# A change to a kernel

A Trainium2 kernel in Tile. Each change is traced through the code before it is run; then its result is given, and at the end why.

## The inputs

The reference program's inputs, by name, type and shape:

~~~text
x: float32 [1250, 512]
src: int32 [40000]
dst: int32 [40000]
L0_gnn_W_self: float32 [512, 512]
L0_gnn_W_neigh: float32 [512, 512]
L0_gnn_b: float32 [512]
L0_ffn_Wr_sp: float32 [512, 8]
L0_ffn_br_sp: float32 [8]
L0_ffn_Wr_fq: float32 [512, 8]
L0_ffn_br_fq: float32 [8]
L0_ffn_Ws1: float32 [512, 256]
L0_ffn_bs1: float32 [256]
L0_ffn_Ws2: float32 [256, 512]
L0_ffn_bs2: float32 [512]
L0_ffn_W1_sp: float32 [8, 512, 256]
L0_ffn_b1_sp: float32 [8, 256]
L0_ffn_W2_sp: float32 [8, 256, 512]
L0_ffn_b2_sp: float32 [8, 512]
L0_ffn_W1_fq: float32 [8, 512, 256]
L0_ffn_b1_fq: float32 [8, 256]
L0_ffn_W2_fq: float32 [8, 256, 512]
L0_ffn_b2_fq: float32 [8, 512]
L1_gnn_Wk: float32 [512, 256]
L1_gnn_bk: float32 [256]
L1_gnn_Wq: float32 [512, 256]
L1_gnn_bq: float32 [256]
L1_gnn_Wv: float32 [512, 256]
L1_gnn_bv: float32 [256]
L1_gnn_Wa: float32 [256, 512]
L1_gnn_ba: float32 [512]
L1_gnn_Wf: float32 [512, 512]
L1_gnn_bf: float32 [512]
L1_ffn_W_gate: float32 [512, 8]
L1_ffn_b_gate: float32 [8]
L1_ffn_W_thr: float32 [512, 1]
L1_ffn_b_thr: float32 [1]
L1_ffn_W_exp: float32 [8, 512, 512]
L1_ffn_b_exp: float32 [8, 512]
~~~

## The kernel

This version passes the check below. Parts that the changes do not touch are left out, as marked.

~~~python
from contextlib import ExitStack
import concourse.bass as bass
import concourse.tile as tile
from concourse import mybir
from concourse.bass import ds
from concourse.masks import make_identity
from concourse._compat import with_exitstack
FP = mybir.dt.float32
FR = mybir.dt.float32r
HP = mybir.dt.float16
I32 = mybir.dt.int32
U16 = mybir.dt.uint16
AF = mybir.ActivationFunctionType
OP = mybir.AluOpType
# ... lines 15 to 20 left out
E = 8
# ... lines 22 to 24 left out
TP = 125
NT = N // TP
KD = D // 128
S = 2 * NT
OV = 2 * E
NB = OV + 16 + 2 * E
SE = E - 2
# ... lines 32 to 38 left out
GC = GE // TP
EC = NE // TP
CW = 14
# ... lines 42 to 47 left out
def kernel_body(ctx: ExitStack, tc: tile.TileContext, a: dict, out: bass.AP):
    nc = tc.nc
    PS = bass.MemoryType.PSUM
    const = ctx.enter_context(tc.tile_pool(name="const", bufs=1))
    persist = ctx.enter_context(tc.tile_pool(name="persist", bufs=1))
    dram = ctx.enter_context(tc.tile_pool(name="dram", bufs=1, space=bass.MemoryType.DRAM))
    stage = ctx.enter_context(tc.tile_pool(name="stage", bufs=2))
# ... lines 55 to 60 left out
    def split(hi, lo, src, engine=nc.vector):
        nc.scalar.copy(hi, src)
        return engine.tensor_tensor(lo, src, hi.bitcast(FP), OP.subtract)
    def fill(s, *parts):
        at, shapes = 0, []
        for m in parts:
            k, c = m.shape[0] // 128, m.shape[1]
# ... lines 68 to 74 left out
    def halves(fetched, pool, which=None, first=0, by_pool=False):
        s, shapes = fetched
        r = []
        for q, (at, k, c) in enumerate(shapes):
            if which in (None, q):
                hi, lo = (pool.tile([128, k, c], FR, name=f"{n}{first + q}", tag=f"{n}{first + q}") for n in ("wh", "wl"))
                split(hi, lo, s[:, at:at + k * c].rearrange("p (k c) -> p k c", k=k), nc.gpsimd if by_pool else nc.vector)
# ... lines 82 to 97 left out
    Ysd = dram.tile([SE * XB * 128, D], FP, name="Ysd")
# ... lines 99 to 115 left out
    O = const.tile([TP, NT + 1, 2 * E], HP, name="O")
    nc.gpsimd.memset(O[:, NT, :], 0.0)
# ... lines 118 to 126 left out
    def scales(mv, i=None):
# ... lines 128 to 130 left out
        nc.vector.scalar_tensor_tensor(shift, mv[:, 0:1], -1.0, rstd, op0=OP.mult, op1=OP.mult)
# ... lines 132 to 134 left out
    def normed(i, scales, by_vector=False, pool=None):
        xn = (pool or xnp).tile([TP, D], FP, name="xn")
        if by_vector:
            nc.vector.tensor_scalar(xn, x[:, i, :], scales[0], scales[1], op0=OP.mult, op1=OP.add)
# ... lines 139 to 176 left out
    def routed(i, xt, psum):
# ... lines 178 to 186 left out
        nc.vector.tensor_scalar(lgt[:, q], dif[:, q], 0.0, -float(E), op0=OP.is_equal, op1=OP.mult)
        nc.vector.tensor_tensor(lgt[:, q], lgt[:, q], e_i[:, None, :].to_broadcast(w), OP.add)
        nc.vector.tensor_reduce(gate[:, q], lgt[:, q], AX.X, OP.min)
        nc.vector.tensor_tensor(O[:, i].rearrange("p (s e) -> p s e", s=2), lgt[:, q],
                                gate[:, q, None].to_broadcast(w), OP.is_equal)
# ... lines 192 to 205 left out
    cj = gp.tile([TP, NT * CW, GC], HP, name="cj")
    nc.vector.tensor_copy(cj, ci[:, :, None].to_broadcast([TP, NT * CW, GC]))
    C = gp.tile([126, NT, NC], FR, name="C")
    Js = [gp.tile([TP, NT, W, GC], HP, name=f"J{q}") for q in range(4)]
# ... lines 210 to 218 left out
    with gctx as ph:
        pss = ph.enter_context(tc.tile_pool(name="pss", bufs=4, space=PS))
# ... lines 221 to 254 left out
        nc.vector.tensor_scalar(hi, ids_i[:, 0, :], 1.0 / TP, -0.496, op0=OP.mult, op1=OP.add)
        nc.vector.tensor_scalar(hi, hi, MAGIC, MAGIC, op0=OP.add, op1=OP.subtract)
        lo = pre.tile([NG, GE], FP, name="lo")
        nc.vector.scalar_tensor_tensor(lo, hi, -float(TP), ids_i[:, 0, :], op0=OP.mult, op1=OP.add)
        nc.vector.scalar_tensor_tensor(dl, hi, float(CW), dl, op0=OP.mult, op1=OP.add)
        cells = gp.tile([TP, 2, NG, GC], HP, name="cells")
        for q, t in enumerate((dl, lo)):
# ... lines 262 to 264 left out
            nc.scalar.copy(cells[:, q].rearrange("p g c -> p c g"), pj)
        pre_ctx.close()
        wp = ph.enter_context(tc.tile_pool(name="wp", bufs=2))
# ... lines 268 to 278 left out
        def steps():
            ws = []
            for f in fetched:
                hi, lo = (wp.tile([128, KD, D], FR, name=n, tag=n) for n in ("wh", "wl"))
                for k in range(KD):
                    part = f[0][:, k * D:(k + 1) * D]
                    nc.scalar.copy(hi[:, k, :], part)
# ... lines 286 to 290 left out
            for i in range(NT):
                lhs = ahead
                for q, w in enumerate(ws):
# ... lines 294 to 300 left out
                    else:
                        nc.scalar.copy(x[:, i, :], p[:TP])
# ... lines 303 to 308 left out
        def finish(j, pa, deg):
# ... lines 310 to 315 left out
            nc.vector.scalar_tensor_tensor(x[:, j, :], pa, rdeg, x[:, j, :], op0=OP.mult, op1=OP.add)
# ... lines 317 to 320 left out
        with tc.If(bad_v == 0) as cond:
            with ExitStack() as arm:
                with tc.tile_pool(name="oh", bufs=4) as oh, \
                        tc.tile_pool(name="psc", bufs=4, space=PS) as psc:
# ... lines 325 to 330 left out
                    def merge(g, pc, base):
                        win = C[:TP, :, ds(base, W)]
                        if g % 2 == 0:
                            nc.tensor.matmul(pc, identr[:TP, :TP], win, start=False, stop=True)
                            nc.scalar.copy(win, pc)
# ... lines 336 to 338 left out
                    for g in range(NG):
# ... lines 340 to 346 left out
                        shape = [TP, NT, CW, GC]
                        nc.vector.tensor_tensor(
                            J[:, :, :CW, :], cj.rearrange("p (i d) c -> p i d c", d=CW),
                            cells[:, 0, g, None, None, :].to_broadcast(shape), OP.is_equal)
                        L = oh.tile([TP, TP, GC], HP, name="L")
                        nc.vector.tensor_tensor(
                            L, cj[:, :TP], cells[:, 1, g, None, :].to_broadcast([TP, TP, GC]), OP.is_equal)
# ... lines 354 to 369 left out
                with tc.tile_pool(name="ctp", bufs=2) as ctp, tc.tile_pool(name="psct", bufs=4, space=PS) as psct:
# ... lines 371 to 398 left out
        with cond.Else():
            with ExitStack() as arm:
# ... lines 401 to 418 left out
                for j in range(NT):
                    pc = psc.tile([TP, 3, BANK], FP, name="spc")
                    for c in range(EC):
                        od = oh.tile([TP, TP], HP, name="od")
                        nc.vector.tensor_scalar(od, cols[:, tok(j)], ids[:, 1, c:c + 1], None, op0=OP.is_equal)
                        os_ = flats[c % 2][:, :N]
                        nc.vector.tensor_scalar(os_, cols[:, :N], ids[:, 0, c:c + 1], None, op0=OP.is_equal)
# ... lines 426 to 453 left out
    def stacked_rows(pool, rows, name):
        n = sum(r.shape[0] for r in rows)
        s = xnp.tile([n, D], FP, name="stk", tag="xn")
        at = 0
        for r in rows:
            nc.sync.dma_start(s[at:at + r.shape[0]], r)
            at += r.shape[0]
        t = pool.tile([96, D], FR, name=name)
        nc.vector.memset(t.bitcast(FP), 0.0)
        for q in (0, 64):
            nc.scalar.copy(t[q:q + n], s)
        nc.vector.tensor_tensor(t[32:32 + n], s, t[:n].bitcast(FP), OP.subtract)
        return t
    def stacked_gates(pool, G, n, psum, name):
        t = pool.tile([96, NP], FR, name=name)
        nc.gpsimd.memset(t.bitcast(FP), 0.0)
        for i0 in range(0, NT, 4):
            ni = min(4, NT - i0)
            pt = psum.tile([128, BANK], FP, name="ptg", tag="sm")
            for i in range(ni):
                nc.tensor.transpose(pt[:n, tok(i)], G[:, i0 + i, :], ident[:TP, :TP])
            src, c = pt[:n, :ni * TP], slice(i0 * TP, (i0 + ni) * TP)
            for q in range(2):
                nc.scalar.copy(t[32 * q:32 * q + n, c], src)
# ... lines 478 to 482 left out
    pss = psctx.enter_context(tc.tile_pool(name="bps", bufs=8, space=PS))
    with ExitStack() as ph:
# ... lines 485 to 518 left out
        def second_product(h, w2, dst):
            y = ep.tile([128, 2, D], FP, name="y", tag="y")
            for b in range(2):
# ... lines 522 to 525 left out
                nc.scalar.copy(y[:, b, :], p)
# ... lines 527 to 547 left out
        fp = fr.enter_context(tc.tile_pool(name="fp", bufs=1))
        with tc.high_priority():
# ... lines 550 to 558 left out
            ones, below = (room[:, 256 + 64 * q:256 + 64 * (q + 1)].bitcast(HP)[:, :TP] for q in range(2))
# ... lines 560 to 568 left out
            node = room[:, 680:680 + S // 2].bitcast(HP)
            nc.vector.tensor_copy(node, node_i)
            unit0 = shared_in(0)
            ws1, = halves(f_sh, ep, 0, by_pool=True)
# ... lines 573 to 578 left out
        colsS = fp.tile([TP, 128, S], HP, name="colsS")
        for q in range(4):
            c = slice(q * 32, (q + 1) * 32)
            nc.scalar.copy(colsS[:, c], cols_i[:, c, None].to_broadcast([TP, 32, S]))
        with tc.high_priority():
            O8 = O[:, :NT].rearrange("p i (s e) -> p (i s) e", s=2)
            pr = pss.tile([TP, NT + 1, 2 * E], FP, name="prk", tag="sm")
            nc.tensor.matmul(pr, below, O, start=True, stop=False)
            for i in range(NT):
                nc.tensor.matmul(pr[:, i + 1:], ones, O[:, i:i + 1, :].to_broadcast([TP, NT - i, 2 * E]),
# ... lines 589 to 591 left out
            nc.vector.tensor_tensor(t8, O8, pr[:, :NT].rearrange("p i (s e) -> p (i s) e", s=2), OP.mult)
            nc.vector.tensor_reduce(rank, t8, AX.X, OP.add)
            blk = fp.tile([TP, S], FP, name="blk")
            nc.vector.tensor_scalar(blk, rank, 1.0 / 128, -0.498, op0=OP.mult, op1=OP.add)
            nc.vector.tensor_scalar(blk, blk, MAGIC, MAGIC, op0=OP.add, op1=OP.subtract)
            row = fp.tile([TP, S], HP, name="row")
            nc.vector.scalar_tensor_tensor(row, blk, -128.0, rank, op0=OP.mult, op1=OP.add)
            more = fp.tile([TP, 2 * E], FP, name="more")
            nc.vector.tensor_scalar(more, pr[:, NT], 1.0, 1.0 / 256, op0=OP.max, op1=OP.mult)
# ... lines 601 to 603 left out
            nc.vector.tensor_tensor(tm, tri, more[:, None, :].to_broadcast([TP, 2 * E, 2 * E]), OP.mult)
# ... lines 605 to 607 left out
            nc.vector.tensor_scalar(step[:, 0], cols[:, :2 * E], 2.0, None, op0=OP.mult)
            nc.vector.tensor_scalar(step[:, 0, E:], step[:, 0, E:], 16.0, None, op0=OP.add)
            nc.vector.tensor_tensor(step[:, 1], ends, more, OP.subtract)
            nc.vector.tensor_scalar(step[:, 1], step[:, 1], 2.0, OV - 2.0, op0=OP.mult, op1=OP.add)
            nc.vector.tensor_tensor(step[:, 1], step[:, 1], step[:, 0], OP.subtract)
            first = fp.tile([TP, 2, S], FP, name="first")
            for q in range(2):
                nc.vector.tensor_tensor(
                    t8.rearrange("p (i s) e -> p i (s e)", s=2), O[:, :NT],
                    step[:, q, None, :].to_broadcast([TP, NT, 2 * E]), OP.mult)
                nc.vector.tensor_reduce(first[:, q], t8, AX.X, OP.add)
            far = fp.tile([TP, S], FP, name="far")
            nc.vector.scalar_tensor_tensor(far, blk, 1.5, first[:, 1], op0=OP.is_gt, op1=OP.mult)
            nc.vector.tensor_tensor(blk, blk, first[:, 0], OP.add)
            blkh = fp.tile([TP, S], HP, name="blkh")
            nc.vector.tensor_tensor(blkh, blk, far, OP.add)
            R = fp.tile([TP, 128, S], HP, name="R")
            nc.vector.tensor_tensor(R, colsS, row[:, None, :].to_broadcast([TP, 128, S]), OP.is_equal)
            B = fp.tile([TP, NB, S], HP, name="B")
            nc.vector.tensor_tensor(B, colsS[:, :NB], blkh[:, None, :].to_broadcast([TP, NB, S]), OP.is_equal)
            nc.vector.tensor_tensor(B, B, node[:, None, :].to_broadcast([TP, NB, S]), OP.mult)
# ... lines 629 to 634 left out
        with tc.high_priority(2000):
            pli = pss.tile([128, NB], FP, name="pli", tag="sm")
            for s in range(S):
                nc.tensor.matmul(pli, R[:, :, s], B[:, :, s], start=(s == 0), stop=(s == S - 1))
            nc.vector.tensor_copy(list_i, pli)
# ... lines 640 to 651 left out
        def biases():
            nc.vector.scalar_tensor_tensor(rank, blkh, 128.0, row, op0=OP.mult, op1=OP.add)
# ... lines 654 to 656 left out
            G = fp.tile([TP, NT, 2 * E + 1], FP, name="G")
            nc.vector.memset(G[:, :, 2 * E:], 1.0)
            nc.vector.tensor_tensor(t8, O8, gate[:, :, None].to_broadcast(wideS), OP.mult)
            nc.vector.tensor_copy(G[:, :, :2 * E], t8.rearrange("p (i s) e -> p i (s e)", s=2))
            return (stacked_gates(bp, G, 2 * E + 1, pss, "Gs"),
# ... lines 662 to 672 left out
        def weights(z):
            st = stages[z % 4]
            if order[z] is None:
                return of_any(nc.values_load(regs2[0:1, 1:2], engines=SPe, max_val=2 * E - 1, **why), st)
            return early[z] if z in early else fetch(st, a["W1_all"][order[z]], a["W2_all"][order[z]]), b1[:, order[z] + 1, :]
        def bring(z):
            return weights(z) + (rows_of(list_i[:, block(z):block(z) + 2]),)
        def gather(i):
# ... lines 681 to 684 left out
            nc.vector.scalar_tensor_tensor(x[:, i, :], yg, gate[:, c:c + 1], x[:, i, :], op0=OP.mult, op1=OP.add)
        got = [bring(z) for z in range(3)]
        def first(z):
            xs = turned(got[z][2])
            w1, = halves(got[z][0], ep, 0, by_pool=z == 0)
# ... lines 690 to 699 left out
        ws2, = halves(f_sh, bp, 1, by_pool=True)
# ... lines 701 to 704 left out
        for z in range(n):
# ... lines 706 to 722 left out
            if z == n - 1:
                wqk = halves(f_qk, wq, by_pool=True)
                wv, = halves(f_v, wq, first=2, by_pool=True)
# ... lines 726 to 748 left out
    with ExitStack() as fr:
        f2 = fr.enter_context(tc.tile_pool(name="df2", bufs=3, side="right"))
        fp = fr.enter_context(tc.tile_pool(name="dfp", bufs=1, side="right"))
# ... lines 752 to 762 left out
        def summed(i):
# ... lines 764 to 767 left out
            with tc.issue_after(last[0]) if last else ExitStack():
                nc.vector.scalar_tensor_tensor(x[:, i, :], yg, gate[:, c:c + 1], x[:, i, :], op0=OP.mult, op1=OP.add)
# ... lines 770 to 837 left out
    gc = gctx.enter_context(tc.tile_pool(name="gc", bufs=1, side="right"))
# ... lines 839 to 861 left out
    def score(s):
# ... lines 863 to 878 left out
        nc.vector.scalar_tensor_tensor(ex[:, :, :n], ex[:, :, :n], 3.0e38,
                                       CTs[t, j][:, None, :n].to_broadcast([TP, 2, n]), op0=OP.min, op1=OP.mult)
        return ex
    def weighed(t, pr, po):
# ... lines 883 to 887 left out
        for q in range(2):
# ... lines 889 to 891 left out
            if t < 2:
                nc.scalar.copy(den[m][r, :n], w)
# ... lines 894 to 896 left out
    def shares(t, m):
# ... lines 898 to 903 left out
        if t < 2:
# ... lines 905 to 911 left out
            nc.gpsimd.tensor_tensor(num[m], num[m], den[m], OP.mult)
        else:
            nc.vector.reciprocal(den[m][:, :n], den[m][:, :n])
            nc.vector.tensor_tensor(num[m][:, :n], num[m][:, :n], den[m][:, :n], OP.mult)
        nc.scalar.copy(oT[t][0][:, m, :n], num[m][:, :n])
# ... lines 917 to 949 left out
    def prepared_gates():
# ... lines 951 to 953 left out
        nc.sync.dma_start(s[:, :, E:], a["L1_ffn_W_thr"].rearrange("(k p) e -> p k e", p=128))
        g["w"] = [gc.tile([128, (KD - 1) * E1 + 128], FR, name=f"wg{q}") for q in range(2)]
        for t in g["w"]:
            nc.gpsimd.memset(t[:, KD * E1:].bitcast(FP), 0.0)
        s = s.rearrange("p k e -> p (k e)")
        nc.vector.tensor_copy(g["w"][0][:, :KD * E1], s)
        nc.gpsimd.tensor_tensor(g["w"][1][:, :KD * E1], s, g["w"][0][:, :KD * E1].bitcast(FP), OP.subtract)
        g["b"] = gc.tile([TP, E1], FP, name="bg")
        nc.sync.dma_start(g["b"][:, :E], a["L1_ffn_b_gate"][None, :].to_broadcast([TP, E]))
        nc.sync.dma_start(g["b"][:, E:], a["L1_ffn_b_thr"][None, :].to_broadcast([TP, 1]))
        ints = gc.tile([TP, 128], I32, name="gints")
        nc.gpsimd.iota(ints, pattern=[[1, 128]], base=0, channel_multiplier=0)
        g["cols"] = gc.tile([TP, 128], FP, name="gcols")
        nc.vector.tensor_copy(g["cols"], ints)
        g["colsh"] = gc.tile([TP, 128], HP, name="gcolsh")
        nc.vector.tensor_copy(g["colsh"], ints)
        g["cols1"] = gc.tile([TP, 128], HP, name="gcols1")
        nc.vector.tensor_scalar(g["cols1"], g["cols"], 1.0, None, op0=OP.add)
        nint = gc.tile([TP, NT], I32, name="nint")
        nc.gpsimd.iota(nint, pattern=[[TP, NT]], base=0, channel_multiplier=1)
        g["node"] = gc.tile([TP, NT], HP, name="gnode")
        nc.vector.tensor_copy(g["node"], nint)
        g["ones"], g["below"] = (gc.tile([TP, TP], HP, name=f"g{n}") for n in ("ones", "below"))
        nc.gpsimd.memset(g["ones"], 1.0)
        nc.gpsimd.affine_select(g["below"], g["ones"], pattern=[[1, TP]], compare_op=OP.is_gt, fill=0.0,
                                base=0, channel_multiplier=-1)
        g["tri"] = gc.tile([1, SE, SE], FP, name="gtri")
        nc.gpsimd.memset(g["tri"], 1.0)
        nc.gpsimd.affine_select(g["tri"], g["tri"], pattern=[[1, SE], [-1, SE]], compare_op=OP.is_ge, fill=0.0,
                                base=0, channel_multiplier=0)
        return g
    AHEAD = 3
    ex_pool = lctx.enter_context(tc.tile_pool(name="dex", bufs=5))
    exs = {s: score(s) for s in range(AHEAD)}
    later = []
    for s, (t, pr, j) in enumerate(steps):
        if s == 8:
            f_a = fetch(stage, a["L1_gnn_Wa"])
            f_f = fetch(stage, a["L1_gnn_Wf"])
            todo = [(wa, f_a, k) for k in range(2)] + [(wf, f_f, k) for k in range(KD)]
        if s % 4 == 3 and s > 12 and todo:
            part(*todo.pop(0))
        if s in (40, 45, 50):
            clear((NB - OV) // 4 + (s - 40) // 5)
        if s == 50:
            gs = prepared_gates()
            w_next = [fetch(stage, a["L1_ffn_W_exp"][e]) for e in range(2)]
        if s + AHEAD < len(steps):
            exs[s + AHEAD] = score(s + AHEAD)
        n = THIRDS[t][1]
        if j == 0:
            po = bank("po")
        for q in range(2):
            nc.tensor.matmul(po[q * 64:(q + 1) * 64, :n], V[:, j, pr, q:q + 2, :], exs[s][:, q, :n],
                             start=(j == 0), stop=(j == NT - 1))
        del exs[s]
        if j == NT - 1:
            weighed(t, pr, po)
            if pr % 2:
                shares(t, pr // 2)
            if later:
                for fn, u in later.pop(0):
                    fn(tt, u, bank)
            if pr == 3 and t < 2:
                later = [[]] * t + [[(out_a, f) for f in range(KD)]] + [[(out_f, u), (out_f, u + 1)] for u in (0, 2) if t == 0]
                tt = t
    out_f(1, 0, bank)
    out_f(1, 1, bank)
    lctx.close()
    actx.close()
    xn2d = dram.tile([N, D], FP, name="xn2d")
    with ExitStack() as ph:
        lp = ph.enter_context(tc.tile_pool(name="lp", bufs=1))
        xctx = ExitStack()
        fx = xctx.enter_context(tc.tile_pool(name="fx", bufs=4, side="right"))
        pss = ph.enter_context(tc.tile_pool(name="lps", bufs=8, space=PS))
        xTh, xTl = (lp.tile([128, KD, NP], FR, name=n) for n in ("gxTh", "gxTl"))
        for t in (xTh, xTl):
            nc.gpsimd.memset(t[:, :, N:].bitcast(FP), 0.0)
        W1 = lp.tile([TP, NT, E1], FP, name="W1")
# ... lines 1034 to 1039 stand in the diff
                src = f[0][:, k * D:(k + 1) * D]
                if by_pool:
                    nc.vector.tensor_copy(hi[:, k, :], src)
                    nc.gpsimd.tensor_tensor(lo[:, k, :], src, hi[:, k, :].bitcast(FP), OP.subtract)
                else:
                    split(hi[:, k, :], lo[:, k, :], src)
            return hi, lo
        def turn(i):
            xn = normed(i, (kept[:, i, 0:1], kept[:, i, 1:2]), i % 2, fx)
            nc.sync.dma_start(xn2d[tok(i), :], xn)
            transposed(xTh[:, :, tok(i)], xTl[:, :, tok(i)], xn, pss)
        def logits(t):
            c0, n, ni = THIRDS[t]
            w = COLS[t]
            p = sm(pss, "plg")
            mm3(p[:, :w], [tuple(t[:, k * E1:k * E1 + 128] for t in gs["w"]) for k in range(KD)],
                [(xTh[:, k, c0:c0 + w], xTl[:, k, c0:c0 + w]) for k in range(KD)])
            lg = fx.tile([E1, 500], FP, name="lg", bufs=2)
            nc.scalar.copy(lg[:, :n], p[:E1, :n])
            i0 = c0 // TP
            pl = pss.tile([TP, 4, E1], FP, name="gpl", tag="sm")
            for i in range(ni):
                nc.tensor.transpose(pl[:, i, :], lg[:, tok(i)], ident[:E1, :E1])
            nc.vector.tensor_tensor(W1[:, i0:i0 + ni], pl[:, :ni], gs["b"][:, None].to_broadcast([TP, ni, E1]), OP.add)
        def gating(i0, i1):
            t, n = slice(i0, i1), i1 - i0
            w8 = [TP, n, E]
            g, th = W1[:, t, :E], W1[:, t, E:E + 1]
            mx, den = (lp.tile([TP, NT], FP, name=nm)[:, :n] for nm in (f"gmx{i0}", f"gden{i0}"))
            nc.vector.tensor_reduce(mx, g, AX.X, OP.max)
            nc.vector.tensor_tensor(g, g, mx[:, :, None].to_broadcast(w8), OP.subtract)
            nc.vector.tensor_scalar(th, th, -1.0, None, op0=OP.mult)
            nc.scalar.activation(W1[:, t], W1[:, t], AF.Exp)
            nc.vector.tensor_reduce(den, g, AX.X, OP.add)
            nc.vector.reciprocal(den, den)
            nc.vector.tensor_scalar(th, th, 1.0, None, op0=OP.add)
            nc.vector.reciprocal(th, th)
            nc.vector.tensor_scalar(th, th, 0.25, None, op0=OP.mult)
            gg = G[:, t]
            nc.vector.tensor_tensor(gg, g, den[:, :, None].to_broadcast(w8), OP.mult)
            nc.vector.tensor_tensor(gg, gg, th.to_broadcast(w8), OP.subtract)
            nc.vector.tensor_scalar(gg, gg, 0.0, None, op0=OP.max)
            nc.vector.tensor_scalar(O[:, t], gg[:, :, 1:1 + SE], 0.0, None, op0=OP.is_gt)
            nc.vector.tensor_reduce(den, gg, AX.X, OP.add)
            nc.vector.scalar_tensor_tensor(den, den, 0.0, den, op0=OP.is_equal, op1=OP.add)
            nc.vector.reciprocal(den, den)
            nc.vector.tensor_tensor(gg, gg, den[:, :, None].to_broadcast(w8), OP.mult)
        def free_bank(name):
            return sm(pss, name)
        def dense(e, w, i):
# ... lines 1090 to 1096 stand in the diff
        for f in range(KD):
            out_a(2, f, free_bank)
        turn(2)
        turn(3)
        out_f(1, 2, free_bank)
        out_f(1, 3, free_bank)
        logits(0)
        out_f(2, 0, free_bank)
# ... lines 1105 to 1117 stand in the diff
        q2 = ph.enter_context(tc.tile_pool(name="gq2", bufs=2))
        wp = ph.enter_context(tc.tile_pool(name="lwp", bufs=2))
        shape = [TP, NT, SE]
        pr = pss.tile([TP, NT + 1, SE], FP, name="gprk", tag="sm")
        nc.tensor.matmul(pr, gs["below"], O, start=True, stop=False)
# ... lines 1123 to 1130 stand in the diff
        nc.vector.tensor_scalar(blk, rank, 1.0 / 128, -0.498, op0=OP.mult, op1=OP.add)
# ... lines 1132 to 1139 stand in the diff
        nc.vector.tensor_tensor(B, gs["colsh"][:, None, None, :XB].to_broadcast([TP, NT, SE, XB]),
                                blkh[:, :, :, None].to_broadcast([TP, NT, SE, XB]), OP.is_equal)
        nc.vector.tensor_tensor(B, B, gs["node"][:, :, None, None].to_broadcast([TP, NT, SE, XB]), OP.mult)
# ... lines 1143 to 1157 stand in the diff
        nc.vector.tensor_scalar(first, gs["cols"][:, :SE], XB * 128.0, None, op0=OP.mult)
        place = qp.tile(shape, I32, name="gplace")
        nc.vector.scalar_tensor_tensor(place, slots, 0.0, first[:, None, :].to_broadcast(shape), op0=OP.max, op1=OP.add)
        MAXB = SE * (XB - XS)
        more = qp.tile([1, SE], FP, name="gmore")
        nc.vector.tensor_scalar(more, pr[0:1, NT], XS * 128.0, 1.0 / 128, op0=OP.max, op1=OP.mult)
        nc.vector.tensor_scalar(more, more, 0.496 - XS, MAGIC, op0=OP.add, op1=OP.add)
        nc.vector.tensor_scalar(more, more, MAGIC, None, op0=OP.subtract)
        tm = qp.tile([1, SE, SE], FP, name="gtm")
        nc.vector.tensor_tensor(tm, gs["tri"], more[:, None, :].to_broadcast([1, SE, SE]), OP.mult)
        ends = qp.tile([1, SE], FP, name="gends")
        nc.vector.tensor_reduce(ends, tm, AX.X, OP.add)
        own = qp.tile([1, MAXB, SE], FP, name="gown")
        nc.vector.tensor_tensor(own, ends[:, None, :].to_broadcast([1, MAXB, SE]),
                                gs["cols"][0:1, :MAXB, None].to_broadcast([1, MAXB, SE]), OP.is_le)
        num = qp.tile([1, 1 + 2 * MAXB], FP, name="gnum")
        nc.vector.tensor_copy(num[:, 0:1], ends[:, SE - 1:])
        ex, un = num[:, 1:1 + MAXB], num[:, 1 + MAXB:]
        nc.vector.tensor_reduce(ex, own, AX.X, OP.add)
        nc.vector.tensor_tensor(own, own, more[:, None, :].to_broadcast([1, MAXB, SE]), OP.mult)
        nc.vector.tensor_reduce(un, own, AX.X, OP.add)
        nc.vector.tensor_tensor(un, gs["cols"][0:1, :MAXB], un, OP.subtract)
        nc.vector.scalar_tensor_tensor(un, ex, float(XB), un, op0=OP.mult, op1=OP.add)
        nc.vector.tensor_scalar(un, un, float(XS), SE * XB - 1.0, op0=OP.add, op1=OP.min)
        nc.vector.tensor_scalar(ex, ex, SE - 1.0, None, op0=OP.min)
        regs3 = qp.tile([1, 1 + 2 * MAXB], I32, name="regs3")
        nc.vector.tensor_copy(regs3, num)
        def rows_of(col):
            xg = q2.tile([128, D], FR, name="gxg", tag="gxg", bufs=7)
            nc.gpsimd.indirect_dma_start(xg.bitcast(FP), None, xn2d[:, :], bass.IndirectOffsetOnAxis(ap=col, axis=0))
            return xg
        def turned(xg):
            pt = pss.tile([128, KD, 128], FR, name="gptx", tag="sm")
            for k in range(KD):
                nc.tensor.transpose(pt[:, k, :], xg[:, k * 128:(k + 1) * 128], identr)
            xs = [q2.tile([128, KD, 128], FR, name=f"gxs{q}", tag=f"gxs{q}", bufs=3) for q in range(2)]
            r = split(*xs, pt.bitcast(FP))
            return xs, r
        def product(xs, w, dst):
            p = sm(pss, "pe")
            mm3(p, [(xs[0][:, k, :], xs[1][:, k, :]) for k in range(KD)], [(w[0][:, k, :], w[1][:, k, :]) for k in range(KD)])
            y = q2.tile([128, D], FP, name="gy", tag="gy", bufs=3)
            nc.scalar.copy(y, p)
            nc.sync.dma_start(dst, y)
        def fetched_back(e, i):
            yg = q2.tile([TP, D], FP, name="gyg", tag="gyg", bufs=6)
            nc.gpsimd.indirect_dma_start(yg, None, Ysd[:(e + 1) * XB * 128, :],
                                         bass.IndirectOffsetOnAxis(ap=place[:, i, e:e + 1], axis=0))
            return yg, e, i
        def combine(yg, e, i):
            nc.vector.scalar_tensor_tensor(x[:, i, :], yg, G[:, i, e + 1:e + 2], x[:, i, :], op0=OP.mult, op1=OP.add)
        units = [(e, b) for e in range(SE) for b in range(XS)]
        asked = 0
        def ask(n):
            nonlocal asked
            for e, b in units[asked:asked + n]:
                got.append(rows_of(list_i[:, e * XB + b:e * XB + b + 1]))
            asked += n
        got = []
# ... lines 1217 to 1230 stand in the diff
            ex = nc.values_load(regs3[0:1, ds(k + 1, 1)], engines=[mybir.EngineType.SP], max_val=SE - 1, **why)
            un = nc.values_load(regs3[0:1, ds(k + 1 + MAXB, 1)], engines=[mybir.EngineType.SP, DVE], max_val=SE * XB - 1, **why)
            f = fetch(stage, a["L1_ffn_W_exp"][ds(ex + 1, 1)].rearrange("o r c -> (o r) c"))
            cur = q2.tile([128, 1], I32, name="gcur", tag="gcur")
            nc.vector.tensor_copy(cur, list_i[:, ds(un, 1)])
            product(turned(rows_of(cur))[0], weights(f, wp), Ysd[ds(un * 128, 128), :])
        waiting, back = [], []
        for at, (e, b) in enumerate(units):
            ask(1)
            cur = nxt
            if got:
                nxt, r = turned(got.pop(0))
            product(cur, w_cur, Ysd[(e * XB + b) * 128:(e * XB + b + 1) * 128, :])
            with tc.issue_after(r.ins):
                while len(back) > 4 or back and not waiting:
                    combine(*back.pop(0))
            for _ in range(2):
                if waiting:
                    back.append(fetched_back(*waiting.pop(0)))
            if b == 1:
                w_after = weights(w_next[e + 2], wp)
                if e + 3 < E:
# ... lines 1253 to 1259 stand in the diff
                w_cur = w_after
                for i in range(2 * e, min(NT, 2 * e + 2)):
                    p = sm(pss, "pb")
                    nc.tensor.matmul(p, Gs[:, wide(i)], bexp, start=True, stop=True)
                    nc.vector.tensor_tensor(x[:, i, :], x[:, i, :], p[:TP], OP.add)
        waiting += [(SE - 1, i) for i in range(NT)]
        waiting.sort(key=lambda t: t[1])
        for i in range(NT):
            for y in back:
                combine(*y)
# ... lines 1270 to 1276 stand in the diff
def kernel(**inputs):
    import numpy as _np
    import concourse.bacc as _bacc
    import concourse.tile as _tile
    from concourse import mybir as _mybir
    from concourse.bass_utils import run_bass_kernel_spmd as _run
    v = {n: _np.asarray(x) for n, x in inputs.items()}
    def cols(b):
        return b.reshape(b.shape[0], -1, 128).transpose(2, 0, 1)
    v["W_selfT"] = v.pop("L0_gnn_W_self").T
    v["W_neighT"] = v.pop("L0_gnn_W_neigh").T
    v["b1_rows"] = cols(_np.concatenate(
        [v.pop("L0_ffn_bs1")[None], v.pop("L0_ffn_b1_sp"), v.pop("L0_ffn_b1_fq")])).transpose(1, 0, 2)
    for q in (1, 2):
        v[f"W{q}_all"] = _np.concatenate([v.pop(f"L0_ffn_W{q}_{s}") for s in ("sp", "fq")])
    for n in ("bq", "bk", "ba"):
        v[f"{n}_cols"] = cols(v.pop(f"L1_gnn_{n}")[None])[:, 0]
    nc = _bacc.Bacc("TRN2", target_bir_lowering=False, num_devices=1)
    arrays, args = {}, {}
    for name, x in v.items():
        x = _np.ascontiguousarray(x)
        arrays[f"in_{name}_dram"] = x
        args[name] = nc.dram_tensor(f"in_{name}_dram", x.shape, _mybir.dt.from_np(x.dtype),
                                    kind="ExternalInput").ap()
    out = nc.dram_tensor("out_0_dram", _OUT, _mybir.dt.float32, kind="ExternalOutput").ap()
    with _tile.TileContext(nc) as tc:
        kernel_body(tc, args, out)
    r = _run(nc, [arrays], core_ids=[0])
    return r.results[0]["out_0_dram"]
~~~

## The check

Each version is built for the chip and then run in the instruction-level simulator with its race detector on. The run must end, and the outputs must be finite and agree with the reference within bounds. A version can fail by a data race, a semaphore race, a deadlock, NaN or inf, wrong values, a read of memory that it has not written, or a refusal by the build. The simulator fills memory that was never written with NaN and refuses most reads of bytes that still belong to an earlier tile. Tile gives a tile its slot at its first write; tiles of one tag take their slots in the order in which the code first writes them, while other ready work may be reordered; a deadlock over slots is found when the kernel is built.

## Change 1, to the kernel above

~~~diff
--- before.py
+++ after.py
@@ -1034,6 +1034,8 @@
         G = lp.tile([TP, NT, E], FP, name="gG")
         O = lp.tile([TP, NT + 1, SE], HP, name="gO")
         nc.gpsimd.memset(O[:, NT, :], 0.0)
+        colsN = lp.tile([TP, 128, NT], HP, name="colsN")
+        nc.scalar.copy(colsN, gs["cols1"][:, :, None].to_broadcast([TP, 128, NT]))
         def weights(f, pool, by_pool=False):
             hi, lo = (pool.tile([128, KD, D], FR, name=n, tag=n) for n in ("wh", "wl"))
             for k in range(KD):
@@ -1090,7 +1092,8 @@
             p = sm(pss, "pe")
             mm3(p, [(xTh[:, k, wide(i)], xTl[:, k, wide(i)]) for k in range(KD)],
                 [(w[0][:, k, :], w[1][:, k, :]) for k in range(KD)])
-            nc.vector.scalar_tensor_tensor(x[:, i, :], p[:TP], G[:, i, e:e + 1], x[:, i, :], op0=OP.mult, op1=OP.add)
+            return lambda: nc.vector.scalar_tensor_tensor(x[:, i, :], p[:TP], G[:, i, e:e + 1], x[:, i, :],
+                                                          op0=OP.mult, op1=OP.add)
         w = weights(w_next[0], lp, by_pool=True)
         turn(0)
         turn(1)
@@ -1105,13 +1108,16 @@
         out_f(2, 1, free_bank)
         for i in range(4, 8):
             turn(i)
+        add = dense(0, w, 0)
         logits(1)
         gating(0, 8)
+        add()
         turn(8)
         turn(9)
+        add = dense(0, w, 1)
         logits(2)
-        dense(0, w, 0)
         gating(8, NT)
+        add()
         xctx.close()
         octx.close()
         qp = ph.enter_context(tc.tile_pool(name="gq", bufs=1))
@@ -1123,8 +1129,7 @@
         for i in range(NT):
             nc.tensor.matmul(pr[:, i + 1:], gs["ones"], O[:, i:i + 1, :].to_broadcast([TP, NT - i, SE]),
                              start=False, stop=(i == NT - 1))
-        dense(0, w, 1)
-        dense(0, w, 2)
+        dense(0, w, 2)()
         rank = qp.tile(shape, FP, name="grank")
         nc.vector.tensor_copy(rank, pr[:, :NT])
         blk = qp.tile(shape, FP, name="gblk")
@@ -1132,8 +1137,8 @@
         nc.vector.tensor_scalar(blk, blk, MAGIC, MAGIC, op0=OP.add, op1=OP.subtract)
         row = qp.tile(shape, FP, name="grow")
         nc.vector.scalar_tensor_tensor(row, blk, -128.0, rank, op0=OP.mult, op1=OP.add)
-        row1 = qp.tile(shape, HP, name="grow1")
-        nc.vector.scalar_tensor_tensor(row1, row, 1.0, O[:, :NT], op0=OP.add, op1=OP.mult)
+        row1 = qp.tile([TP, SE, NT], HP, name="grow1")
+        nc.vector.scalar_tensor_tensor(row1.rearrange("p e i -> p i e"), row, 1.0, O[:, :NT], op0=OP.add, op1=OP.mult)
         blkh = qp.tile(shape, HP, name="gblkh")
         nc.vector.tensor_copy(blkh, blk)
         B = qp.tile([TP, NT, SE, XB], HP, name="gB")
@@ -1143,15 +1148,14 @@
         list_i = qp.tile([128, SE * XB], I32, name="glist")
         pli = pss.tile([128, SE * XB], FP, name="gpli", tag="sm")
         def rows_list(e):
-            R = q2.tile([TP, NT, 128], HP, name="gR")
-            nc.vector.tensor_tensor(R, gs["cols1"][:, None, :].to_broadcast([TP, NT, 128]),
-                                    row1[:, :, e, None].to_broadcast([TP, NT, 128]), OP.is_equal)
+            R = q2.tile([TP, 128, NT], HP, name="gR")
+            nc.vector.tensor_tensor(R, colsN, row1[:, None, e, :].to_broadcast([TP, 128, NT]), OP.is_equal)
             c = slice(e * XB, (e + 1) * XB)
             for i in range(NT):
-                nc.tensor.matmul(pli[:, c], R[:, i, :], B[:, i, e, :], start=(i == 0), stop=(i == NT - 1))
+                nc.tensor.matmul(pli[:, c], R[:, :, i], B[:, i, e, :], start=(i == 0), stop=(i == NT - 1))
             nc.vector.tensor_copy(list_i[:, c], pli[:, c])
         rows_list(0)
-        dense(0, w, 3)
+        dense(0, w, 3)()
         slots = qp.tile(shape, FP, name="gslots")
         nc.vector.scalar_tensor_tensor(slots, rank, -1.0, O[:, :NT], op0=OP.add, op1=OP.add)
         first = qp.tile([TP, SE], FP, name="gfirst")
@@ -1217,14 +1221,13 @@
         ask(XS)
         for e in range(1, SE):
             rows_list(e)
-            if e == 2:
-                dense(0, w, 4)
-        w_cur = weights(w_next[1], wp)
+        w_cur = weights(w_next[1], wp, by_pool=True)
         w_next.append(fetch(stage, a["L1_ffn_W_exp"][2]))
         ask(1)
         Gs = stacked_gates(qp, G, E, pss, "gGs")
         bexp = stacked_rows(qp, [a["L1_ffn_b_exp"]], "bexp")
         nxt, _ = turned(got.pop(0))
+        dense(0, w, 4)()
         why = dict(min_val=0, skip_runtime_bounds_check_because="clamped above")
         n_ov = nc.values_load(regs3[0:1, 0:1], max_val=MAXB, **why)
         with tc.For_i(0, n_ov, 1) as k:
@@ -1253,7 +1256,7 @@
                     w_next.append(fetch(stage, a["L1_ffn_W_exp"][e + 3]))
             if b == 2:
                 if e + 5 < NT:
-                    dense(0, w, e + 5)
+                    dense(0, w, e + 5)()
                 if e > 0:
                     waiting += [(e - 1, i) for i in range(NT)]
             if b == XS - 1:
@@ -1270,7 +1273,7 @@
             back = []
             while waiting and waiting[0][1] <= i:
                 combine(*fetched_back(*waiting.pop(0)))
-            dense(E - 1, w_cur, i)
+            dense(E - 1, w_cur, i)()
             nc.sync.dma_start(out[tok(i), :], x[:, i, :])
     gctx.close()
 _OUT = (N, D)
~~~

### Trace

1. The hunks, in order.
 - (a) `colsN`, a `[TP, 128, NT]` HP tile in `lp`, is new and is filled by `nc.scalar.copy` from `gs["cols1"]`.
 - (b) `dense` now returns a lambda holding the `scalar_tensor_tensor`; its matmuls are still issued at the call and its PSUM tile comes from `sm(pss, "pe")`.
 - (c) `dense(0, w, 0)` moves before `logits(1)` and `dense(0, w, 1)` before `logits(2)`, each with `add()` after a gating.
 - (d) `dense(0, w, 2)()` stays in place.
 - (e) `row1` becomes `[TP, SE, NT]`, written through a rearranged view.
 - (f) `R` becomes `[TP, 128, NT]`, read as `R[:, :, i]`.
 - (g) `dense(0, w, 3)()` stays in place.
 - (h) `dense(0, w, 4)` moves from the `e == 2` trip to after `turned`, and `w_cur` is made with `by_pool=True`.
 - (i) The last two `dense` calls gain `()`.

2. `colsN` first: who writes its source? `prepared_gates` runs `nc.vector.tensor_scalar(g["cols1"], g["cols"], 1.0, None, op0=OP.add)` at `s == 50`, and `gs` is bound there. The tile lies in `gc`, entered on `gctx`, which closes on the last line of the body. Values 1 to 128 are exact in fp16. The copy reads `[:, :, None]` broadcast to 125 x 128 x 10, SBUF to SBUF on ScalarE. `colsS` is built with the same kind of operand. NT is 10: `gating(0, 8)`, `turn(8)`, `turn(9)` and `gating(8, NT)` cover all tiles.

3. Space for `colsN` is 128 * 10 * 2 = 2560 bytes per partition. `R` keeps 2560 bytes per buffer and `row1` keeps 120 bytes. The sizes of `fx`'s neighbours, `D`, `GE` and the pools behind `octx` stand in omitted lines, so no total can be formed. This is a remaining unknown, not a finding.

4. Does delaying the addition let `p` be read after its bank was handed on? The lambda is traced as a reader of `p` when `add()` is called, and Tile's release depends on all accessors. Between `dense(0, w, 0)` and its `add()`, `logits(1)` first writes `plg` and `gpl`; `gating` writes no PSUM. So three banks of `bufs=8` are taken while `p` is held. The second pair is the same, with `logits(2)`. `plg` is freed by `nc.scalar.copy(lg...)` and `gpl` by the addition into `W1`; neither waits for `add()`. No slot cycle follows, even if the eight slots are taken in rotation, since only two allocations come between.

5. Are the operands of the early `dense` written? `dense(0, w, 0)` reads `xTh[:, k, wide(0)]`. Its output is `p` with `p[:TP]` used, so `wide` presumably spans 128 columns, 0 to 127, needing `turn(0)` and `turn(1)`; both come earlier, as do `turn(4)` to `turn(7)`. `dense(0, w, 1)` needs columns 125 to 252, from `turn(1)` and `turn(2)`. `w` is written by `weights(w_next[0], lp, by_pool=True)` before `turn(0)`. These read-after-write edges are known to Tile.

6. The addition reads `G[:, 0, 0:1]` and later `G[:, 1, 0:1]`. `gating(0, 8)` writes `G[:, 0:8]`, ending with the final `tensor_tensor(gg, gg, den...)`. The first `add()` stands after that call, so it takes the normalised gate. The second stands after `gating(8, NT)`, also after. Is `x[:, 0, :]` wanted unmodified by something in between? `turn(0)` normed it long before, and `turn(8)` and `turn(9)` read other rows. `out_f(2, ...)` is issued before the `add()`s. The sum order into `x[:, 0]` keeps expert 0 first.

7. Does the lambda capture a changing name? `p`, `e` and `i` are locals of one `dense` call, so each closure has its own. `add` is called before it is rebound. Every `dense` call in the diff is either called at once or through `add`: tiles 0, 1, 2, 3, 4, then `e + 5` for 5 to 9, then `E - 1` for all. No addition is dropped; tile 4 is now added once, after `turned`.

8. `row1`: the output view `"p e i -> p i e"` has shape `[125, 10, 6]`, equal to `row` and `O[:, :NT]`. Element (p, i, e) goes to offset e * 10 + i. The read `row1[:, None, e, :]` is `[125, 1, 10]`, broadcast to `[125, 128, 10]`. The order of `None` before an integer does not itself appear elsewhere in the print; `cells[:, 0, g, None, None, :]` and `step[:, q, None, :]` show both kinds mixed in one index, so it has ordinary meaning.

9. Run `rows_list(e)`: R[p, c, i] is 1 where c + 1 equals row1[p, e, i]. For an unselected token `row1` is 0, and c + 1 starts at 1, so there is no match. The matmul for i = 0, a middle 5 and last 9 uses `R[:, :, i]`, K = 125, M = 128 with a column step of 10 elements, against `B[:, i, e, :]`. The Trainium skill's tensor-engine page lists column steps from -1,023 to 1,024 for fast weight load, so 10 lies inside. The sum over i equals the old one. All groups write disjoint columns of the `pli` bank, each completed before the next group starts: the groups are issued in sequence on TensorE, so each `start` clears bits only of finished groups. `R` has two buffers; the third writer waits on the first's matmuls.

10. `pli` lives until `rows_list(5)`. Removing `dense(0, w, 4)` from between trips lowers the PSUM pressure. Its new place reads `w`, `xTh` and `G`, all in `lp`, still open, and comes before the dynamic loop. Its bank is drained at once by the call.

11. `weights(w_next[1], wp, by_pool=True)`: VectorE copies to `hi`, and GpSimd subtracts into `lo`. All operands are SBUF, so the ban on PSUM for GpSimd is not touched. Does the GpSimd queue cycle? Ahead of it stand the `ask(XS)` gathers, which need `list_i` and `gxg` slots; behind it `ask(1)`. The subtraction needs only the stage data and `hi`. The next `fetch(stage, ...)` needs the slot of `w_next[0]`, whose readers finished with `w`; the loop's fetch waits on this subtraction, which waits on nothing later. Closed.

12. Weighing: no fault found. The riskiest new access is the delayed read of `p` across `logits` and `gating`; it is closed by Tile's release depending on all accessors, and `pss` having `bufs=8` with two allocations in between leaves no slot cycle. What remains uncertain is the 2560 bytes of `colsN`, whose total cannot be formed. The version is expected to pass.

Verdict before the run: it passes the check (chance of passing: 87 in 100).

### Result

The version passed the check.

## Why change 1 passed

A near version read memory that it had not written, or went out of bounds:

~~~text
RuntimeError: Attempt to read data for sbuf tensor gG_28332 (id: 4358) accessed memory that's potentially conflicting with
  - V_26282 (line 829, id: 4072)
~~~

From that version to this one:

~~~diff
--- before.py
+++ after.py
@@ -1093,5 +1093,6 @@
             mm3(p, [(xTh[:, k, wide(i)], xTl[:, k, wide(i)]) for k in range(KD)],
                 [(w[0][:, k, :], w[1][:, k, :]) for k in range(KD)])
-            nc.vector.scalar_tensor_tensor(x[:, i, :], p[:TP], G[:, i, e:e + 1], x[:, i, :], op0=OP.mult, op1=OP.add)
+            return lambda: nc.vector.scalar_tensor_tensor(x[:, i, :], p[:TP], G[:, i, e:e + 1], x[:, i, :],
+                                                          op0=OP.mult, op1=OP.add)
         w = weights(w_next[0], lp, by_pool=True)
         turn(0)
@@ -1108,12 +1109,14 @@
         for i in range(4, 8):
             turn(i)
-        dense(0, w, 0)
+        add = dense(0, w, 0)
         logits(1)
         gating(0, 8)
+        add()
         turn(8)
         turn(9)
-        dense(0, w, 1)
+        add = dense(0, w, 1)
         logits(2)
         gating(8, NT)
+        add()
         xctx.close()
         octx.close()
@@ -1127,5 +1130,5 @@
             nc.tensor.matmul(pr[:, i + 1:], gs["ones"], O[:, i:i + 1, :].to_broadcast([TP, NT - i, SE]),
                              start=False, stop=(i == NT - 1))
-        dense(0, w, 2)
+        dense(0, w, 2)()
         rank = qp.tile(shape, FP, name="grank")
         nc.vector.tensor_copy(rank, pr[:, :NT])
@@ -1153,5 +1156,5 @@
             nc.vector.tensor_copy(list_i[:, c], pli[:, c])
         rows_list(0)
-        dense(0, w, 3)
+        dense(0, w, 3)()
         slots = qp.tile(shape, FP, name="gslots")
         nc.vector.scalar_tensor_tensor(slots, rank, -1.0, O[:, :NT], op0=OP.add, op1=OP.add)
@@ -1225,5 +1228,5 @@
         bexp = stacked_rows(qp, [a["L1_ffn_b_exp"]], "bexp")
         nxt, _ = turned(got.pop(0))
-        dense(0, w, 4)
+        dense(0, w, 4)()
         why = dict(min_val=0, skip_runtime_bounds_check_because="clamped above")
         n_ov = nc.values_load(regs3[0:1, 0:1], max_val=MAXB, **why)
@@ -1254,5 +1257,5 @@
             if b == 2:
                 if e + 5 < NT:
-                    dense(0, w, e + 5)
+                    dense(0, w, e + 5)()
                 if e > 0:
                     waiting += [(e - 1, i) for i in range(NT)]
@@ -1271,5 +1274,5 @@
             while waiting and waiting[0][1] <= i:
                 combine(*fetched_back(*waiting.pop(0)))
-            dense(E - 1, w_cur, i)
+            dense(E - 1, w_cur, i)()
             nc.sync.dma_start(out[tok(i), :], x[:, i, :])
     gctx.close()
~~~

In `dense` the addition reads `G[:, i, e:e + 1]`, and `gG` gets its first write only inside `gating`, at `nc.vector.tensor_tensor(gg, g, ...)`. Hoisting `dense(0, w, 0)` above `gating(0, 8)` is safe only if the addition stays behind. The returned lambda does this: the matmuls are issued early, while `add()` stands after `gating(0, 8)`, so Tile sees the write of `G[:, 0]` before the read.

The near version called `dense(0, w, 0)` at the same place with the addition inside it. The message says that a read of `gG_28332` met bytes that potentially still belong to `V_26282`. It does not name the reading instruction, but the diff moves only the two additions, and the one of `dense(0, w, 0)` is the only printed read of `G` ahead of `gating(0, 8)`. Its `dense(0, w, 1)` came after `gating(0, 8)`, which had already written `G[:, 1]`, so that call was not at fault.

The deciding rule is the check's: most reads of bytes that still belong to an earlier tile are refused, this one among them, and a tile has its slot only from its first write. In the kernel before the change, the same addition was protected by `dense(0, w, 0)` standing after `gating(0, 8)`. On a chip (not run), no earlier write of `G` exists for the semaphores to wait on, so the addition would scale by foreign bytes and spoil `x[:, 0, :]`.

The trace in hindsight. Step 6 decided it: "The first `add()` stands after that call, so it takes the normalised gate." Recounted: 128 * 10 * 2 = 2560 bytes for `colsN`, 6 * 10 * 2 = 120 for `row1`, and `plg` and `gpl` as the two PSUM allocations between `dense` and `add()`. Step 12 ranked the delayed PSUM read as the riskiest access; the near version broke at the read of `G` that step 6 had closed. Step 3 left the space total open because lines were left out, and step 5 guessed the width of `wide`; the pass settles the first for this build, and for the second shows that the columns which `wide` names were written in time. The order of `None` before an integer in step 8 is settled too.

To carry over. When a call that computes and then accumulates is hoisted to start its matmuls early, check every operand of its trailing vector instruction, here the gate `G[:, i, e:e + 1]`, for a write that stands before the new place of that instruction in the code.
